# A change to a kernel

A Trainium2 kernel in raw Bass. Each change is traced through the code before it is run; then its result is given, and at the end why.

## The inputs

From the reference program:

~~~python
kernel_name = 'mk_decoder_preln_d2_seqx_r4_38a69a'
~~~

The reference program's inputs, by name, type and shape:

~~~text
x: float32 [8, 256, 256]
ctx_768: float32 [8, 256, 192]
L0_attn_Wq: float32 [4, 256, 256]
L0_attn_bq: float32 [4, 256]
L0_attn_Wk: float32 [4, 256, 256]
L0_attn_bk: float32 [4, 256]
L0_attn_Wv: float32 [4, 256, 256]
L0_attn_bv: float32 [4, 256]
L0_attn_Wo: float32 [4, 256, 256]
L0_attn_bo: float32 [4, 256]
L0_attn_W1: float32 [4, 256, 1024]
L0_attn_b1: float32 [4, 1024]
L0_attn_W2: float32 [4, 1024, 256]
L0_attn_b2: float32 [4, 256]
L0_attn_g1: float32 [4, 256]
L0_attn_be1: float32 [4, 256]
L0_attn_g2: float32 [4, 256]
L0_attn_be2: float32 [4, 256]
L0_attn_gf: float32 [256]
L0_attn_bef: float32 [256]
L0_xattn_Wv: float32 [128, 256]
L0_xattn_bv: float32 [128]
L0_xattn_Wt: float32 [128, 192]
L0_xattn_bt: float32 [128]
L0_ffn_gate_w: float32 [256, 8]
L0_ffn_w0: float32 [256, 256]
L0_ffn_b0: float32 [256]
L0_ffn_w1: float32 [256, 256]
L0_ffn_b1: float32 [256]
L1_attn_in_proj_w: float32 [1024, 256]
L1_attn_in_proj_b: float32 [1024]
L1_attn_conv_w: float32 [512, 1, 4]
L1_attn_conv_b: float32 [512]
L1_attn_x_proj_w: float32 [96, 512]
L1_attn_dt_proj_w: float32 [512, 64]
L1_attn_dt_proj_b: float32 [512]
L1_attn_out_proj_w: float32 [256, 512]
L1_attn_out_proj_b: float32 [256]
L1_attn_A_log: float32 [512, 16]
L1_attn_D: float32 [512]
L1_xattn_Wq: float32 [256, 512]
L1_xattn_Wk: float32 [192, 512]
L1_xattn_Wv: float32 [192, 512]
L1_xattn_Wo: float32 [512, 256]
L1_xattn_bo: float32 [256]
L1_ffn_Wr: float32 [256, 8]
L1_ffn_br: float32 [8]
L1_ffn_W1: float32 [8, 256, 1024]
L1_ffn_b1: float32 [8, 1024]
L1_ffn_W2: float32 [8, 1024, 256]
L1_ffn_b2: float32 [8, 256]
~~~

## The kernel

This version passes the check below. Parts that the changes do not touch are left out, as marked.

~~~python
import numpy as np
import concourse.bass as bass
from concourse import mybir
from contextlib import ExitStack
# ... lines 5 to 10 stand in the diff
P = 128
B, S, D = 8, 256, 256
N = B * S
NT = N // P
KC = D // P
PAIRS = B // 2
TT = 4
W = TT * P
L, H, HD, FF = 4, 16, 16, 1024
FM = FF // P
VA = 32
HB = P // VA
# ... lines 23 to 29 stand in the diff
QH, QD = 8, 64
QI = QH * QD
QC = QI // P
NE, EF, CAP = 8, 1024, N * 2 // 8
# ... lines 34 to 52 stand in the diff
    i = np.arange(P)
    c[:, C_ID:C_ID + P] = np.eye(P)
# ... lines 55 to 57 left out
    c[:, C_BD:C_BD + KC * P] = (i // HD)[:, None] == (np.arange(KC * P) // VA)[None, :]
    c[:, C_EVEN] = (i // HD) % 2 == 0
    c[:, C_MID] = DECAY_MID
# ... lines 61 to 67 stand in the diff
        self.eng, self.sem, self.base, self.n = eng, sem, 0, 0
    def loop(self, it, per):
# ... lines 70 to 79 left out
    def mark(self, ins):
        self.n += 1
        ins.then_inc(self.sem, 1)
        return self.base + self.n
    def passed(self, count):
        self.eng.wait_ge(self.sem, count)
    def after(self, ins):
        self.passed(self.mark(ins))
    def apart(self, ins):
        self.n += 1
        ins.then_inc(self.sem, 1)
        hold(self.eng, self.sem, self.base + self.n)
def hold(eng, sem, value):
    eng.wait_ge(sem, value)
    eng.sem_inc(HELD[0], 1)
# ... lines 95 to 121 left out
def decoder(nc, t, out):
    ctx = ExitStack()
    def sem(name):
        return ctx.enter_context(nc.semaphore(name))
    ts = bass.ts
    ARENA = 51 * 1024 + 576
    arena = ctx.enter_context(nc.sbuf_tensor("arena", [P, ARENA], F32))
# ... lines 129 to 131 left out
    const = keep(C_ALL)
    stats, mv, ve, rstd = keep(TT, 6), keep(TT, 2), keep(TT), keep(TT)
    lgall = keep(NT, 8)
    ident, tri = const[:, C_ID:C_ID + P], const[:, C_TRI:C_TRI + P]
# ... lines 136 to 143 stand in the diff
    wq, wk, wv, wo = a(KC, D), a(KC, D), a(KC, D), a(KC, D)
    w1, w2 = a(KC, FF), a(FM, D)
    qkb, qkb1 = a(2 * KC), a(2 * KC)
    b1 = a(FM)
    hbuf, hT = a(TT, D), a(KC, W)
    expq = a(2 * KC, W)
    qf, kf, kE, kO = a(KC, W), a(KC, W), a(KC, W), a(KC, W)
# ... lines 151 to 155 left out
    att, attT = a(TT, D), a(KC, W)
    xb, r1, y, yb = a(TT, D), a(TT, D), a(TT, D), a(TT, D)
# ... lines 158 to 169 stand in the diff
    cw = cols[:, 10:10 + IC * KCONV].rearrange("p (c k) -> p c k", c=IC)
    conv_b, dt_b, skip = cols[:, 26:30], cols[:, 30:34], cols[:, 34:38]
    rows2 = a(4 * D + 2 * D + NE)
    r_gf, r_bef, r_out, r_xo = (rows2[:, i * D:(i + 1) * D] for i in range(4))
    r_pair, r_r = rows2[:, 4 * D:6 * D], rows2[:, 6 * D:6 * D + NE]
    acol = a(IC, NS)
    assert a.at == ARENA and layers_top <= EARLY, (a.at, layers_top, EARLY)
    a = Arena(arena, PHASE)
    w_q, w_k, w_v, w_o = a(KC, QI), a(2, QI), a(2, QI), a(QC, D)
    xc, xn, xnT = a(TT, D), a(TT, D), a(KC, W)
    ctxT = a(2, W)
    STAGE = a.at
    vT, tT, vsq, tsq, tn, vn, dn = a(W), a(W), a(W), a(W), a(W), a(TT), a(TT, D)
    a = Arena(arena, STAGE)
    lg, gmax, gsum, cmp8, cnt2, coef = a(TT, E0), a(TT), a(TT), a(TT, E0), a(2, TT), a(2, TT)
# ... lines 185 to 195 stand in the diff
    xpad = arena[:, units_at:units_at + IC * 2 * (S + KCONV - 1)].rearrange("p (c s t) -> p c s t", c=IC, s=2)
    soft_e, soft_l, soft_d, soft_r = chunks_at(units_at), chunks_at(units_at + IC * W), dtx, chunks_at(late + 2 * NG * W)
    xr, xrT = uh[0].rearrange("p n (t d) -> p (n t) d", d=D), dA[0]
    qT, kT, vv = a(QC, W), a(QC, W), a(TT, QI)
# ... lines 200 to 202 left out
    assert a.at <= EARLY, (a.at, EARLY)
    a = Arena(arena, STAGE)
    cmp3, cnt, sel, top = a(NT, NE), a(NT, NE), a(NT, NE), [a(NT, NE) for _ in range(2)]
    picked, before, rank = a(NT, NE), a(NT, NE), a(NT, NE)
# ... lines 207 to 212 left out
    b1e, b2e = [a(EF // P) for _ in range(2)], [a(D) for _ in range(2)]
    xg, xgT, gTe, ye = [a(TT, D) for _ in range(2)], a(KC, W), a(EF // P, W), [a(TT, D) for _ in range(2)]
# ... lines 215 to 225 stand in the diff
    bvo_in, ln1_in, ln2_in = sem("bvo_in"), sem("ln1_in"), sem("ln2_in")
    dve_step, pool_step, act_step = sem("dve_step"), sem("pool_step"), sem("act_step")
# ... lines 228 to 245 left out
    vt_done, vt_ready, nrm_done, nrm_ready, dots_done = (sem(n) for n in ("vt_done", "vt_ready", "nrm_done", "nrm_ready", "dots_done"))
    gate_done, gl_ready, ge_ready, pair_done, eb_ready, sil_ready = (
# ... lines 248 to 261 stand in the diff
    logits_ready, sel_ready, rank_done, lt_ready, gexp_ready, places_ready = (
        sem(n) for n in ("logits_ready", "sel_ready", "rank_done", "lt_ready", "gexp_ready", "places_ready"))
    scattered, tr3_done, tr3_out, up3_done, gelu3_ready = (sem(n) for n in ("scattered", "tr3_done", "tr3_out", "up3_done", "gelu3_ready"))
    we_in, xg_in, down3_done, ye_ready, ye_kept = ([sem(f"{n}{j}") for j in range(2)] for n in ("we_in", "xg_in", "down3_done", "ye_ready", "ye_kept"))
    back_in, final_ready = [sem(f"back_in{p}") for p in range(PAIRS)], sem("final_ready")
    HELD[0] = sem("held")
    V_BV, V_BO, V_G1, V_BE1, V_B2, V_G2, V_BE2 = range(7)
    LAYERS_DONE = 2 * PAIRS * (L + 1)
    W2_IN, CROSS_W_IN = 16 * 13, 16 * 6
    GROUPS = PAIRS + 4 * L * PAIRS + PAIRS
# ... lines 272 to 274 left out
    def two(tile, s):
# ... lines 276 to 278 left out
    def _(sp):
        sp.dma_start(const, t["consts"]).then_inc(const_in, 16)
        for p in range(PAIRS):
            sp.dma_start(xst[:, TT * p:TT * p + TT, :],
                         t["x"][p * W:(p + 1) * W, :].rearrange("(t p) d -> p t d", p=P)).then_inc(x_in[p], 16)
        def layer_weights(l, first):
            def after(sem, per_pair):
                if not first:
                    sp.wait_ge(sem, l * PAIRS * per_pair)
# ... lines 288 to 294 left out
            sp.dma_start(vecs[:, V_BV:V_G1, :], t["rows"][l, V_BV:V_G1].partition_broadcast(P)).then_inc(bvo_in, 16)
# ... lines 296 to 298 left out
            sp.dma_start(vecs[:, V_G1:V_B2, :], t["rows"][l, V_G1:V_B2].partition_broadcast(P)).then_inc(ln1_in, 16)
# ... lines 300 to 304 left out
            if not first:
                sp.wait_ge(h_ready, 2 * PAIRS + 2 * l * PAIRS)
            sp.dma_start(vecs[:, V_B2:, :], t["rows"][l, V_B2:].partition_broadcast(P)).then_inc(ln2_in, 16)
# ... lines 308 to 316 left out
        for dst, name in ((w_dt, "ssm_dt"), (cols, "cols"), (acol, "a_log")):
            sp.dma_start(dst, t[name]).then_inc(w_in_2, 16)
        sp.dma_start(rows2, t["rows2"].partition_broadcast(P)).then_inc(w_in_2, 16)
        with sp.Fori(1, L) as l:
# ... lines 321 to 326 left out
            sp.dma_start(dst[0:CT - P, 1, :], t[name][P:CT, :]).then_inc(w_cross_in, 16)
# ... lines 328 to 337 stand in the diff
                loads = ExitStack()
                q = 0
            else:
                loads = sp.Fori(1, NE // 2)
            with loads as at:
                q = 0 if first else at
                for j in range(2):
                    if not first:
# ... lines 346 to 350 left out
                    sp.dma_start(b2e[j], t["L1_ffn_b2"][e].partition_broadcast(P)).then_inc(we_in[j], 16)
# ... lines 352 to 354 left out
        for p in range(PAIRS):
            sp.wait_ge(final_ready, TT * p + TT)
            sp.dma_start(out[p * W:(p + 1) * W, :].rearrange("(t p) d -> p t d", p=P), xst[:, TT * p:TT * p + TT, :]).then_inc(out_done, 16)
        sp.wait_ge(out_done, 16 * PAIRS)
    @block.gpsimd
    def _(pool):
        step = Steps(pool, pool_step)
# ... lines 362 to 376 left out
        def layer(n, attn, ffn, end=None):
# ... lines 378 to 395 left out
            if ffn:
                hold(pool, ln2_in, 16 * lf + 16)
                for s in range(2):
                    hold(pool, y_ready, 2 * m + s + 1)
                    nc.gpsimd.tensor_tensor(two(yb, s), two(y, s), row(V_B2, 2), ALU.add).then_inc(yb_ready, 1)
# ... lines 401 to 405 left out
        step.at(L * PAIRS * 4 + PAIRS)
# ... lines 407 to 409 left out
        def mixer(p, q):
            groups = 0 if q is None else 5 * q + 4
            step.at(groups if q is None else groups + q + 1)
            if p is not None:
                for k in range(4):
                    if k == 3:
                        half = slice(IC // 2, IC)
# ... lines 417 to 434 stand in the diff
            if q is not None:
                deviations(GROUPS + groups + (5 if p is not None else 1), 0, TT)
                hold(pool, xr_ready, q + 1)
# ... lines 438 to 441 left out
        pool.wait_ge(xf_kept, PAIRS + 1)
        for i in range(NT):
            for k in range(2):
                nc.gpsimd.indirect_dma_start(
                    out=rows_to, out_offset=bass.IndirectOffsetOnAxis(ap=into[k][:, i:i + 1], axis=0), in_=hst[:, i, :], in_offset=None,
                    bounds_check=NE * CAP - 1, oob_is_err=False).then_inc(scattered, 16)
# ... lines 448 to 451 left out
        for j in range(2):
            pool.wait_ge(ye_kept[j], 16 * (NE // 2))
        for i in range(NT):
            for k in range(2):
                nc.gpsimd.indirect_dma_start(
                    out=back[:, 2 * i + k, :], out_offset=None, in_=rows_back,
                    in_offset=bass.IndirectOffsetOnAxis(ap=outof[k][:, i:i + 1], axis=0),
                    bounds_check=NE * CAP - 1, oob_is_err=False).then_inc(back_in[i // TT], 16)
    @block.scalar
    def _(act):
        def layer(n, attn, ffn, end=None):
            m = n - 1
            def evacuate(k, dst, src):
                act.wait_ge(tr_done, 6 * n + k + 1)
                nc.scalar.copy(dst, src).then_inc(tr_out, 1)
            if attn:
                for k in range(KC):
                    evacuate(k, hT[:, k, :], pt[k][:, :])
                for j in range(2 * KC):
                    act.wait_ge(min_ready, 4 * n + j + 1)
                    nc.scalar.activation(expq[:, j, :], expq[:, j, :], ACT.Exp).then_inc(exp_ready, 1)
            if ffn:
                for s in range(2):
                    act.wait_ge(ytr_done, 2 * m + s + 1)
                    nc.scalar.copy(yT[:, :, s * S:(s + 1) * S], pt[s][:, :].rearrange("p (k t) -> p k t", k=KC)).then_inc(ytr_out, 1)
                act.wait_ge(w1_in, 32 * ffn[0] + 32)
            for half in range(2):
                if ffn:
                    for i in range(FM // 2 * half, FM // 2 * (half + 1)):
                        act.wait_ge(up_done, FM * m + i + 1)
                        nc.scalar.activation(gT[:, i, :], pa[i % 4][:, :], ACT.Gelu, bias=b1[:, i:i + 1]).then_inc(gelu_ready, 1)
# ... lines 483 to 485 left out
            def weighed(tile):
                act.wait_ge(av_done, 4 * n + tile + 1)
                nc.scalar.copy(num[tile % 2], po[tile % 2][:, :].rearrange("p (b q) -> p b q", b=H // HB)).then_inc(num_out, 1)
# ... lines 489 to 502 left out
        a_ = nc.scalar.activation
        step = Steps(act, act_step)
        act.wait_ge(w_in_2, W2_IN)
        a_(acol, acol, ACT.Exp).then_inc(a_exp, 1)
        step.enter()
        def mixer(p, q):
            def input_transposed(k):
# ... lines 510 to 535 stand in the diff
                    bank = (pt[r % 2], pa[2 + r % 2], pa[r % 4])[r // 4]
                    nc.scalar.copy((kT, vv, qT)[r // 4][:, r % 4, :], bank[:, :]).then_inc(qkv_out, 1)
            def cross(i):
                if i % 2 == 0 and 1 <= i // 2 <= 16:
# ... lines 540 to 544 left out
                    for b in range(2):
                        last = a_(pexp[u % 2][:, b, :], bank_score[:, b * S:(b + 1) * S], ACT.Exp, bias=nm[:, u % 4, b:b + 1], scale=SCALE,
                                  accum_out=sm[:, tile, h0 + 2 * b:h0 + 2 * b + 1])
                    last.then_inc(pexp_ready, 1)
                if i % 2 == 1 and 0 <= (i - 3) // 2 < 16:
# ... lines 550 to 553 left out
                    nc.scalar.copy(pT[u % 2], bank_tr[:, :].rearrange("p (b i) -> p b i", b=4)).then_inc(pT_out, 1)
                if i % 8 == 3 and i >= 11:
                    act.wait_ge(at2T_done, 4 * q + (i - 11) // 8 + 1)
                    nc.scalar.copy(at2T, bank_tr[:, :].rearrange("p (k t) -> p k t", k=QC)).then_inc(at2T_out, 1)
            if p is not None:
                step.at(ACT_STEPS * p)
                for k, (i, full, square, norm, of) in enumerate(((1, tT, tsq, tn, pa[3][:, :]), (0, vT, vsq, vn, pa[2][:, 0:TT]))):
# ... lines 561 to 563 left out
                    a_(full, pa[i][:, :], ACT.Identity, bias=sim_b[:, i:i + 1]).then_inc(vt_ready, 1)
                    a_(square, pa[i][:, :], ACT.Square, bias=sim_b[:, i:i + 1]).then_inc(vt_ready, 1)
                    act.wait_ge(nrm_done, 2 * p + k + 1)
                    a_(norm, of, ACT.Sqrt).then_inc(nrm_ready, 1)
                input_transposed(2)
                act.wait_ge(gl_ready, p + 1)
                a_(lg, lg, ACT.Exp).then_inc(ge_ready, 1)
                for i in range(TT):
                    act.wait_ge(eb_ready, TT * p + i + 1)
                    a_(eb[:, i, :], eb[:, i, :], ACT.Silu).then_inc(sil_ready, 1)
# ... lines 574 to 576 left out
                for c in range(IC):
                    act.wait_ge(in_done, 8 * p + c + 1)
                    a_(xpad[:, c, :, 3:3 + S], pa[c][:, :].rearrange("p (s t) -> p s t", s=2), ACT.Identity,
                       bias=in_b[:, c:c + 1]).then_inc(in_out, 1)
                for c in range(IC):
                    act.wait_ge(conv_ready, IC * p + c + 1)
                    a_(xs[:, c, :], xs[:, c, :], ACT.Silu).then_inc(xs_ready, 1)
                    if c < IC - 1:
                        gated(c)
# ... lines 586 to 592 stand in the diff
                    a_(soft_e[:, c, :], pa[c][:, :], ACT.Abs, bias=dt_b[:, c:c + 1]).then_inc(abs_ready, 1)
                act.wait_ge(abs_ready, IC * p + IC)
                halves = [slice(0, IC // 2), slice(IC // 2, IC)]
                for half in halves:
                    a_(soft_e[:, half], soft_e[:, half], ACT.Exp, scale=-1.0).then_inc(soft_e_ready, 1)
# ... lines 598 to 613 stand in the diff
                projected(4, 8)
                input_transposed(6)
                projected(8, 12)
            if q is not None:
                for s in range(2):
                    act.wait_ge(xrT_done, 2 * q + s + 1)
                    nc.scalar.copy(xrT[:, :, s * S:(s + 1) * S], pt[s][:, :].rearrange("p (k t) -> p k t", k=KC)).then_inc(xrT_out, 1)
        ssm_and_cross(act, mixer)
        act.wait_ge(lt_ready, 1)
        a_(gexp, gexp, ACT.Exp).then_inc(gexp_ready, 1)
        with act.Fori(0, NE // 2) as q:
            for j in range(2):
                for s in range(2):
                    act.wait_ge(tr3_done, 4 * q + 2 * j + s + 1)
                    nc.scalar.copy(xgT[:, :, s * S:(s + 1) * S], pt[s][:, :].rearrange("p (k t) -> p k t", k=KC)).then_inc(tr3_out, 1)
                act.wait_ge(we_in[j], 64 * q + 64)
                for m in range(EF // P):
                    act.wait_ge(up3_done, 16 * q + 8 * j + m + 1)
                    a_(gTe[:, m, :], pa[m % 4][:, :], ACT.Gelu, bias=b1e[j][:, m:m + 1]).then_inc(gelu3_ready, 1)
    @block.vector
    def _(dve):
        step = Steps(dve, dve_step)
# ... lines 636 to 664 left out
        def layer(n, attn, ffn, end=None):
# ... lines 666 to 675 left out
            def scaled(group, s, rows, dst, gamma):
                dve.wait_ge(rstd_ready, PAIRS + 4 * m + ended + group + 1)
# ... lines 678 to 681 left out
            if ffn:
                lf, pf = ffn
                dve.wait_ge(xb_ready, m + 1)
                dve.wait_ge(h_ready, 2 * PAIRS + 2 * m)
# ... lines 686 to 693 left out
                for s in range(2):
                    scaled(s, s, r1, y, V_G1)
                    v.tensor_tensor(two(y, s), two(y, s), row(V_BE1, 2), ALU.add).then_inc(y_ready, 1)
            if attn:
# ... lines 698 to 709 left out
                v.tensor_scalar(kE, kf, const[:, C_EVEN:C_EVEN + 1], None, ALU.mult).then_inc(keo_ready, 1)
                v.tensor_scalar(kO, kf, const[:, C_ODD:C_ODD + 1], None, ALU.mult).then_inc(keo_ready, 1)
# ... lines 712 to 723 left out
            def mask_scores(tile):
                if tile >= 2:
                    dve.wait_ge(av_done, 4 * n + tile - 1)
                for g in range(4):
                    i = 4 * tile + g
                    dve.wait_ge(sc_done, 16 * n + i + 1)
                    v.tensor_tensor(scm[:, i % 8, :, :], pa[g][:, :].rearrange("p (h q) -> p h q", h=4),
                                    tri.unsqueeze(1).broadcast_to([P, 4, P]), ALU.mult).then_inc(scm_ready, 1)
            def divide(tile):
# ... lines 733 to 736 left out
                v.tensor_tensor(att[:, tile, :].rearrange("p (h e) -> p h e", h=H), num[:, :, 0:HD],
                                den[:, tile, :].unsqueeze(2).broadcast_to([P, H, HD]), ALU.mult).then_inc(att_ready, 1)
            def ffn_residual(s):
                dve.wait_ge(down_done, 2 * m + s + 1)
                dve.wait_ge(yb_ready, 2 * m + s + 1)
                v.tensor_tensor(two(r1, s), po[s][:, :].rearrange("p (t d) -> p t d", t=2), two(yb, s), ALU.add).then_inc(down_out, 1)
                dve.wait_ge(down_out, 2 * m + s + 1)
                statistics(s, r1)
            def ffn_normalised(s):
                scaled(2 + s, s, r1, r1, V_G2)
                v.tensor_tensor(hst[:, bass.ds(pf * TT + 2 * s, 2), :], two(r1, s), row(V_BE2, 2), ALU.add).then_inc(h_ready, 1)
# ... lines 748 to 768 left out
            if end is not None:
                dve.wait_ge(w_in_2, W2_IN)
                hold(dve, h_ready, 2 * PAIRS + 2 * m + 2)
                rows_of = [hst[:, bass.ds(end * TT + i, 1), :].rearrange("p a d -> p (a d)") for i in range(TT)]
                pair = hst[:, ts(end, TT), :]
                step.after(normalise(PAIRS + 4 * m + ended + 5, 0, rows_of, rows_of))
                for gain, op in ((r_gf, ALU.mult), (r_bef, ALU.add)):
                    step.after(v.tensor_tensor(pair, pair, gain.unsqueeze(1).broadcast_to([P, TT, D]), op))
                step.after(v.tensor_tensor(xst[:, ts(end, TT), :], xst[:, ts(end, TT), :], pair, ALU.add))
            assert step.n == (ATTN_STEPS if attn else 0) + (FFN_STEPS if ffn else 0) + (END_STEPS if end is not None else 0)
        attention_and_ffn(dve, layer)
        step.at(L * PAIRS * (ATTN_STEPS + FFN_STEPS) + PAIRS * END_STEPS)
# ... lines 781 to 787 stand in the diff
        def mixer(p, q):
            step.at((SSM_STEPS * p if p is not None else SSM_STEPS * PAIRS) + (CROSS_STEPS * q if q is not None else 0))
            xct, xnt = [xc[:, i, :] for i in range(TT)], [xn[:, i, :] for i in range(TT)]
            def wide(r, n):
                return r.unsqueeze(1).broadcast_to([P, n, r.shape[1]])
# ... lines 793 to 795 left out
            def cross(i):
                if i % 2 == 0 and i // 2 < 16:
                    u = i // 2
                    dve.wait_ge(s2_done, 16 * q + u + 1)
                    step.after(v.tensor_reduce(mx[:, u % 4, :], bank_score[:, :].rearrange("p (b j) -> p b j", b=2), AX, ALU.max))
                    v.tensor_scalar(nm[:, u % 4, :], mx[:, u % 4, :], -SCALE, None, ALU.mult).then_inc(nm_ready, 1)
                if i % 8 == 0 and i >= 8:
# ... lines 803 to 805 left out
                    v.tensor_tensor(at2.rearrange("p (h d) -> p h d", h=QH), bank_av[:, :].rearrange("p (h d) -> p h d", h=QH),
                                    sm[:, tile, :].unsqueeze(2).broadcast_to([P, QH, QD]), ALU.mult).then_inc(at2_ready, 1)
                if i % 8 == 3 and i >= 11:
                    tile = (i - 11) // 8
                    row_of = xst[:, bass.ds(q * TT + tile, 1), :].rearrange("p a d -> p (a d)")
                    dve.wait_ge(wo2_done, 4 * q + tile + 1)
# ... lines 812 to 831 stand in the diff
                    hold(dve, tr2_done, TR2 * p)
# ... lines 833 to 838 left out
                for i in range(TT):
                    last = v.tensor_scalar(dn[:, i, :], tn[:, (i // 2) * S:(i // 2 + 1) * S], vn[:, i:i + 1], 1.0 / SIM_EPS, ALU.mult, ALU.min)
# ... lines 841 to 851 left out
                v.tensor_tensor(lg, gates, gmax.unsqueeze(2).broadcast_to([P, TT, E0]), ALU.subtract).then_inc(gl_ready, 1)
# ... lines 853 to 862 left out
                for i in range(TT + 1):
                    if i < TT:
                        dve.wait_ge(pair_done, TT * p + i + 1)
                        v.tensor_tensor(eb[:, i, :], (po[0], pa[1], pa[2], pa[3])[i][:, :], r_pair, ALU.add).then_inc(eb_ready, 1)
# ... lines 867 to 875 left out
                for c in range(IC):
                    dve.wait_ge(in_out, 8 * p + c + 1)
                    dst = xs[:, c, :].rearrange("p (s t) -> p s t", s=2)
                    for tap in range(KCONV):
                        at = KCONV - 1 - tap
                        src, w_tap = xpad[:, c, :, at:at + S], cw[:, c, at:at + 1]
                        if tap == 0:
                            last = v.tensor_scalar(dst, src, w_tap, conv_b[:, c:c + 1], ALU.mult, ALU.add)
                        else:
                            last = v.scalar_tensor_tensor(dst, src, w_tap, dst, ALU.mult, ALU.add)
# ... lines 886 to 900 stand in the diff
                halves = [slice(0, IC // 2), slice(IC // 2, IC)]
# ... lines 902 to 905 left out
                step.after(v.tensor_scalar(soft_r, soft_e, 0.5, -1.0, ALU.mult, ALU.add))
                for k, half in enumerate(halves):
                    dve.wait_ge(soft_u_ready, 2 * p + k + 1)
                    ins = v.scalar_tensor_tensor(soft_e[:, half], soft_d[:, half], 1.0, soft_e[:, half], ALU.subtract, ALU.subtract)
                    if k:
                        ins.then_inc(lost_ready, 1)
                    else:
                        lost = step.mark(ins)
                half = halves[0]
                step.passed(lost)
                step.after(v.tensor_tensor(soft_e[:, half], soft_e[:, half], soft_r[:, half], ALU.mult))
                step.after(v.tensor_tensor(dt[:, half], dt[:, half], soft_e[:, half], ALU.add))
                for k, half in enumerate(halves):
                    dve.wait_ge(soft_ready, 2 * p + k + 1)
                    step.after(v.scalar_tensor_tensor(soft_l[:, half], soft_d[:, half], 1.0, soft_l[:, half], ALU.is_gt, ALU.mult))
                    if k:
                        dve.wait_ge(corrected, p + 1)
# ... lines 923 to 928 stand in the diff
                elif i:
                    cross(i - 1)
            if q is not None:
                cross(UNITS - 1)
            if p is not None:
                for c in range(IC):
                    dve.wait_ge(ysum_done, UNITS * p + UNITS - IC + c + 1)
                    step.after(v.scalar_tensor_tensor(dtx[:, c, :], xs[:, c, :], skip[:, c:c + 1], pa[c][:, :], ALU.mult, ALU.add))
                    v.tensor_tensor(dtx[:, c, :], dtx[:, c, :], zs[:, c, :], ALU.mult).then_inc(yg_ready, 1)
            if q is not None:
                cross(UNITS)
# ... lines 940 to 960 left out
        dve.wait_ge(logits_ready, PAIRS)
# ... lines 962 to 973 left out
        v.tensor_tensor(gexp, lt[1], lt[0], ALU.subtract).then_inc(lt_ready, 1)
# ... lines 975 to 995 left out
        def experts_out(q, first):
            for j in range(2):
# ... lines 998 to 1000 left out
                for s in range(2):
                    dve.wait_ge(down3_done[j], 2 * q + s + 1)
                    v.tensor_tensor(two(ye[j], s), po[s][:, :].rearrange("p (t d) -> p t d", t=2),
                                    b2e[j].unsqueeze(1).broadcast_to([P, 2, D]), ALU.add).then_inc(ye_ready[j], 1)
# ... lines 1005 to 1007 left out
        dve.wait_ge(x_kept, PAIRS + 1)
        for i in range(NT):
# ... lines 1010 to 1012 left out
            v.scalar_tensor_tensor(xst[:, i, :], back[:, 2 * i + 1, :], gate[1][:, i:i + 1], xst[:, i, :], ALU.mult, ALU.add).then_inc(final_ready, 1)
    @block.tensor
    def _(pe):
        mm = nc.tensor.matmul
# ... lines 1017 to 1168 left out
        def mixer(p, q):
            def input_transposed(k, n):
                pe.wait_ge(xn_ready, XN * p + n)
                for s in range(2):
                    if k:
                        pe.wait_ge(tr2_out, TR2 * p + k + s - 1)
                    for c in range(KC):
                        for i in range(2):
# ... lines 1177 to 1187 stand in the diff
                for n in range(NG):
                    last = mm(pa[c][:, :], ident, uh[i % len(uh)][:, n, :], start=g == 0 and n == 0, stop=g == NS // NG - 1 and n == NG - 1)
                last.then_inc(ysum_done, 1)
            def scores2(u):
# ... lines 1192 to 1196 left out
                for b in range(2):
                    last = mm(bank_score[:, b * S:(b + 1) * S], qT[ts(e, QD), 2 * j + b, ts(tile, P)],
# ... lines 1199 to 1260 left out
            if p is not None:
# ... lines 1262 to 1265 left out
                mm(pa[1][:, :], w_st[0:CT - P, 1, :], ctxT[0:CT - P, 1, :], start=False, stop=True).then_inc(vt_done, 1)
                pe.wait_ge(vt_ready, 4 * p + 2)
                mm(pa[3][:, :], ones, tsq, start=True, stop=True).then_inc(nrm_done, 1)
# ... lines 1269 to 1290 left out
                for m in range(2 * IC):
# ... lines 1292 to 1296 left out
                    for c in range(KC):
                        last = mm(bank[:, :], w_in[:, c, ts(m, P)], xnT[:, c, :], start=c == 0, stop=c == KC - 1)
                    last.then_inc(in_done, 1)
                    for c in ((0,), (1,), (2, 3), ())[m - IC] if m >= IC else ():
                        if c == 0:
                            pe.wait_ge(in_out, 8 * p + 1)
                        pe.wait_ge(xs_ready, IC * p + c + 1)
# ... lines 1304 to 1328 stand in the diff
                    state_sum(i - 1)
                if q is not None:
                    cross(i)
            if p is not None:
# ... lines 1333 to 1335 left out
                for s in range(2):
                    for i in range(2):
                        for c in range(IC):
                            last = mm(pa[s][:, ts(i, D)], dtx[:, c, ts(2 * s + i, P)], w_out[:, c, :], start=c == 0, stop=c == IC - 1)
# ... lines 1340 to 1371 left out
        mm(pa[1][:, 0:NT * NE], ones, flat_sel, start=True, stop=True).then_inc(rank_done, 1)
# ... lines 1373 to 1403 left out
def host_arrays(inputs):
    f = {k: np.asarray(a) for k, a in inputs.items()}
    c = np.ascontiguousarray
    rows = [f["L0_attn_" + n] for n in ("bv", "bo", "g1", "be1", "b2", "g2", "be2")]
    cols = lambda a: a.reshape(L, -1, P).transpose(0, 2, 1)
    arrays = {
        "consts": shape_constants(),
        "x": f["x"].reshape(N, D),
        "rows": np.stack(rows, 1),
        "qk_bias": np.concatenate([cols(f["L0_attn_bq"]), cols(f["L0_attn_bk"])], 2),
        "b1_cols": cols(f["L0_attn_b1"]),
    }
    arrays["b1e_cols"] = f["L1_ffn_b1"].reshape(NE, EF // P, P).transpose(0, 2, 1)
# ... lines 1417 to 1420 left out
    chunks = lambda a: a.reshape(-1, P).T
    arrays |= {
# ... lines 1423 to 1429 stand in the diff
            chunks(f["L0_xattn_bv"]), chunks(f["L0_xattn_bt"]), chunks(f["L1_attn_in_proj_b"]),
            f["L1_attn_conv_w"].reshape(IC, P, KCONV).transpose(1, 0, 2).reshape(P, -1),
            chunks(f["L1_attn_conv_b"]), chunks(f["L1_attn_dt_proj_b"]), chunks(f["L1_attn_D"])], 1),
        "rows2": np.concatenate([f["L0_attn_gf"], f["L0_attn_bef"], f["L1_attn_out_proj_b"], f["L1_xattn_bo"],
# ... lines 1434 to 1448 left out
~~~

## The check

Each version is built for the chip and then run in the instruction-level simulator with its race detector on. The run must end, and the outputs must be finite and agree with the reference within bounds. A version can fail by a data race, a semaphore race, a deadlock, NaN or inf, wrong values, a read of memory that it has not written, or a refusal by the build. The simulator fills memory that was never written with NaN and refuses most reads of bytes that still belong to an earlier tile.

## Change 1, to the kernel above

~~~diff
--- before.py
+++ after.py
@@ -5,6 +5,7 @@
 F32 = mybir.dt.float32
 BF16 = mybir.dt.bfloat16
 I32 = mybir.dt.int32
+I16 = mybir.dt.int16
 ALU = mybir.AluOpType
 ACT = mybir.ActivationFunctionType
 AX = mybir.AxisListType.X
@@ -23,7 +24,7 @@
 LN_EPS, ATT_EPS = 1e-5, 1e-6
 HX, CT, E0 = 128, 192, 8
 DI, NS, DTR, KCONV = 512, 16, 64, 4
-PARTS, BC = 3, 2 * NS
+BC = 2 * NS
 IC = DI // P
 NG = 2
 UNITS = NS // NG * IC
@@ -34,19 +35,18 @@
 SIM_EPS = 1e-8
 NORM_MIN = 1e-30
 DECAY_TOP = 1.0 - 2.0 ** -15
-DECAY_MID = DECAY_TOP + 2.0 ** -16 - 2.0 ** -24
-DECAY_GRID = 384.0
+DECAY_STEPS = 2.0 ** 15
+DECAY_MID = DECAY_STEPS - 0.5 - 2.0 ** -9
 SCALE = QD ** -0.5
 ATTN_STEPS, FFN_STEPS = 9, 12
 END_STEPS = 5
-SSM_STEPS, CROSS_STEPS = 91, 22
-ACT_STEPS = UNITS
+SSM_STEPS, CROSS_STEPS = 55, 22
+ACT_STEPS = 2 * UNITS
 CROSS_SLOTS = 36
 C_ID, C_TRI, C_STRICT, C_ONES, C_BD = 0, 128, 256, 384, 512
 C_EVEN = C_BD + KC * P
 C_ODD, C_MHALF, C_SLOT = C_EVEN + 1, C_EVEN + 2, C_EVEN + 6
-C_ROW = C_SLOT + 8
-C_MID = C_ROW + BC
+C_MID = C_SLOT + 8
 C_ALL = C_MID + 1
 def shape_constants():
     c = np.zeros((P, C_ALL), np.float32)
@@ -61,7 +61,6 @@
     c[:, C_ODD] = (i // HD) % 2 == 1
     c[:, C_MHALF:C_MHALF + 4] = -0.5
     c[:, C_SLOT:C_SLOT + 8] = 512.0 * np.arange(8)
-    c[:, C_ROW:C_ROW + BC] = (i % BC)[:, None] == np.arange(BC)[None, :]
     return c
 class Steps:
     def __init__(self, eng, sem):
@@ -136,8 +135,6 @@
     strict, ones = const[:, C_STRICT:C_STRICT + P], const[:, C_ONES:C_ONES + P]
     mhalf, slot0 = const[:, C_MHALF:C_MHALF + TT], const[:, C_SLOT:C_SLOT + 8]
     head_mask = const[:, C_BD:C_BD + KC * P]
-    bc_parts = ctx.enter_context(nc.sbuf_tensor("bc_parts", [PARTS * BC, W], BF16))
-    row_of_bc = ctx.enter_context(nc.sbuf_tensor("row_of_bc", [PARTS * BC, BC], BF16))
     PHASE = keep.at
     a = Arena(arena, PHASE)
     vecs = a(7, D)
@@ -158,12 +155,12 @@
     yT, gT = a(KC, W), a(FM, W)
     zero = gT[:, 0:4, :].rearrange("p m t -> p (m t)")
     layers_top = a.at
-    EARLY = ARENA - (4 * HX + KC * E0 + KC * 2 * D + KC * 2 * DI + IC * (DTR + PARTS * BC) + DI + IC * D + KC * NE
+    EARLY = ARENA - (4 * HX + KC * E0 + KC * 2 * D + KC * 2 * DI + IC * (DTR + BC) + DI + IC * D + KC * NE
                      + 2 + 2 * IC + IC * KCONV + 3 * IC + 6 * D + NE + IC * NS)
     a = Arena(arena, EARLY)
     w_sv, w_st = a(KC, HX), a(2, HX)
     w_gate, w_pair = a(KC, E0), a(KC, 2 * D)
-    w_in, w_xp, w_dt, w_out = a(KC, 2 * DI), a(IC, DTR + PARTS * BC), a(DI, rows=DTR), a(IC, D)
+    w_in, w_xp, w_dt, w_out = a(KC, 2 * DI), a(IC, DTR + BC), a(DI, rows=DTR), a(IC, D)
     w_r = a(KC, NE)
     cols = a(2 + 2 * IC + IC * KCONV + 3 * IC)
     sim_b, in_b = cols[:, 0:2], cols[:, 2:2 + 2 * IC]
@@ -185,11 +182,14 @@
     eb = a(TT, 2 * D)
     a = Arena(arena, STAGE)
     zs, xs, dt, dtx = a(IC, W), a(IC, W), a(IC, W), a(IC, W)
-    dtr, bc = a(W, rows=DTR), a(W, rows=PARTS * BC)
+    dtr, bc = a(W), a(W, rows=BC)
+    steps16 = dtr.bitcast(I16).rearrange("p (n t) -> p n t", n=NG)
+    dtr = dtr[0:DTR, :]
     late = a.at
     Bs, Cs = zip(*((a(NG, W), a(NG, W)) for _ in range(2)))
     units_at = a.at
     dA, uh = [a(NG, W) for _ in range(2)], [a(NG, W) for _ in range(2)]
+    dA.append(a(NG, W))
     uh.append(xn.rearrange("p t d -> p (t d)").rearrange("p (n t) -> p n t", n=NG))
     def chunks_at(at):
         return arena[:, at:at + IC * W].rearrange("p (c t) -> p c t", c=IC)
@@ -215,11 +215,12 @@
     back = arena[:, weights_at:weights_at + 2 * NT * D].rearrange("p (i d) -> p i d", d=D)
     assert a.at <= ARENA, a.at
     rows_to = nc.dram_tensor("rows_to_experts", (NE * CAP, D), F32, kind="Internal").ap()
+    bc_rows = nc.dram_tensor("bc_rows", (PAIRS, BC, W), F32, kind="Internal").ap()
     rows_back = nc.dram_tensor("rows_from_experts", (NE * CAP, D), F32, kind="Internal").ap()
     pa = [ctx.enter_context(nc.psum_tensor(f"pa{i}", [P, 512], F32)) for i in range(4)]
     pt = [ctx.enter_context(nc.psum_tensor(f"pt{i}", [P, 512], F32)) for i in range(2)]
     po = [ctx.enter_context(nc.psum_tensor(f"po{i}", [P, 512], F32)) for i in range(2)]
-    bank_row, bank_score, bank_tr, bank_av = pt[0], pt[1], po[0], po[1]
+    bank_score, bank_tr, bank_av = pt[1], po[0], po[1]
     gate_banks = (po[0], po[1], pa[1], po[0])
     const_in, x_in = sem("const_in"), [sem(f"x_in{p}") for p in range(PAIRS)]
     qkv_w_in, wo_in, w1_in, w2_in = sem("qkv_w_in"), sem("wo_in"), sem("w1_in"), sem("w2_in")
@@ -248,14 +249,15 @@
         sem(n) for n in ("gate_done", "gl_ready", "ge_ready", "pair_done", "eb_ready", "sil_ready"))
     in_done, in_out, conv_ready, xs_ready, xp_done, xp_out = (
         sem(n) for n in ("in_done", "in_out", "conv_ready", "xs_ready", "xp_done", "xp_out"))
-    dtp_done, soft_ready, dt_ready, bc_done, bc_out = (sem(n) for n in ("dtp_done", "soft_ready", "dt_ready", "bc_done", "bc_out"))
+    dtp_done, soft_ready, dt_ready, bc_kept = (sem(n) for n in ("dtp_done", "soft_ready", "dt_ready", "bc_kept"))
+    rows_in, starts_ready = [sem(f"rows_in{j}") for j in range(2)], sem("starts_ready")
     da_ready, scan_done, hc_ready, ysum_done, yg_ready, proj_done = (
         sem(n) for n in ("da_ready", "scan_done", "hc_ready", "ysum_done", "yg_ready", "proj_done"))
     qkv_done, qkv_out, s2_done, nm_ready, pexp_ready = (sem(n) for n in ("qkv_done", "qkv_out", "s2_done", "nm_ready", "pexp_ready"))
     pT_done, pT_out, av2_done, at2_ready, wo2_done = (sem(n) for n in ("pT_done", "pT_out", "av2_done", "at2_ready", "wo2_done"))
     route_done, wo2_out = sem("route_done"), sem("wo2_out")
-    lost_ready, corrected, start_ready = sem("lost_ready"), sem("corrected"), sem("start_ready")
-    u_ready, dtx_ready, bc_split, sel_row_ready = sem("u_ready"), sem("dtx_ready"), sem("bc_split"), sem("sel_row_ready")
+    lost_ready, corrected = sem("lost_ready"), sem("corrected")
+    u_ready, dtx_ready = sem("u_ready"), sem("dtx_ready")
     at2T_done, at2T_out = sem("at2T_done"), sem("at2T_out")
     xr_ready, xrT_done, xrT_out = sem("xr_ready"), sem("xrT_done"), sem("xrT_out")
     soft_e_ready, soft_u_ready, abs_ready, relu_ready = sem("soft_e_ready"), sem("soft_u_ready"), sem("abs_ready"), sem("relu_ready")
@@ -328,10 +330,24 @@
         def context(p):
             sp.dma_start(ctxT[:, 0, :], t["ctxT"][0:P, ts(p, W)]).then_inc(ctx_in, 16)
             sp.dma_start(ctxT[0:CT - P, 1, :], t["ctxT"][P:CT, ts(p, W)]).then_inc(ctx_in, 16)
+        def spread_rows(p):
+            sp.wait_ge(xp_out, 2 * p + 2)
+            sp.dma_start(bc_rows[p], bc).then_inc(bc_kept, 16)
+            sp.wait_ge(bc_kept, 16 * p + 16)
+            for g in range(NS // NG):
+                if g == 1:
+                    sp.wait_ge(lost_ready, p + 1)
+                    sp.wait_ge(corrected, p + 1)
+                if g >= 2:
+                    sp.wait_ge(hc_ready, UNITS * p + IC * (g - 1))
+                for first, tile in ((0, Bs[g % 2]), (NS, Cs[g % 2])):
+                    sp.dma_start(tile, bc_rows[p, first + g * NG:first + g * NG + NG, :].partition_broadcast(P)).then_inc(rows_in[g % 2], 16)
         context(0)
+        spread_rows(0)
         with sp.Fori(1, PAIRS) as p:
             sp.wait_ge(qkv_done, 12 * p - 4)
             context(p)
+            spread_rows(p)
         sp.wait_ge(logits_ready, PAIRS)
         for first in (True, False):
             if first:
@@ -417,18 +433,9 @@
                         hold(pool, lost_ready, p + 1)
                         step.apart(nc.gpsimd.tensor_tensor(soft_e[:, half], soft_e[:, half], soft_r[:, half], ALU.mult))
                         nc.gpsimd.tensor_tensor(dt[:, half], dt[:, half], soft_e[:, half], ALU.add).then_inc(corrected, 1)
-                        for i in range(UNITS):
-                            g, c = i // IC, i % IC
-                            hold(pool, da_ready, UNITS * p + i + 1)
-                            nc.gpsimd.memset(dA[i % 2].rearrange("p n (s t) -> p (n s) t", s=2)[:, :, 0], DECAY_TOP).then_inc(start_ready, 1)
-                            if i >= len(uh):
-                                hold(pool, ysum_done, UNITS * p + i - len(uh) + 1)
-                            if i in (0, 1):
-                                hold(pool, dtx_ready, 2 * p + 1 + i)
-                            if c == 0:
-                                hold(pool, bc_out, 32 * p + 2 * NG * (g + 1))
-                            nc.gpsimd.tensor_tensor(uh[i % len(uh)], dtx[:, c, :].unsqueeze(1).broadcast_to([P, NG, W]), Bs[g % 2],
-                                                    ALU.mult).then_inc(u_ready, 1)
+                        hold(pool, dt_ready, 2 * p + 2)
+                        for one in dA:
+                            nc.gpsimd.memset(one.rearrange("p n (s t) -> p (n s) t", s=2)[:, :, 0], 0.0).then_inc(starts_ready, 1)
                     deviations(GROUPS + groups + k + 1, 0, TT)
                 hold(pool, xc_ready, p + 1)
                 nc.gpsimd.tensor_copy(xst[:, ts(p, TT), :], xc).then_inc(x_kept, 1)
@@ -510,26 +517,29 @@
                 for s in range(2):
                     act.wait_ge(tr2_done, TR2 * p + k + s + 1)
                     nc.scalar.copy(xnT[:, :, s * S:(s + 1) * S], pt[s][:, :].rearrange("p (k t) -> p k t", k=KC)).then_inc(tr2_out, 1)
-            def row_copied(g, k):
-                act.wait_ge(bc_done, 32 * p + 2 * NG * g + k + 1)
-                if k == 0 and g >= 2:
-                    act.wait_ge(hc_ready, UNITS * p + IC * (g - 1))
-                nc.scalar.copy((Bs, Cs)[k % 2][g % 2][:, k // 2, :], bank_row[:, :]).then_inc(bc_out, 1)
             def gated(c):
                 act.wait_ge(in_done, 8 * p + IC + c + 1)
                 a_(zs[:, c, :], gate_banks[c][:, :], ACT.Silu, bias=in_b[:, IC + c:IC + c + 1]).then_inc(in_out, 1)
-            def decay(i):
+            def past_start(tile):
+                return tile.rearrange("p n (s t) -> p (n s) t", s=2)[:, :, 1:]
+            def decay_exp(i):
                 g, c = i // IC, i % IC
                 if i < IC:
                     act.wait_ge(dt_ready, 2 * p + 1 + i // 2)
                 if i == 1:
                     act.wait_ge(corrected, p + 1)
-                if i >= 2:
-                    act.wait_ge(scan_done, UNITS * p + i - 1)
+                if i >= len(dA):
+                    act.wait_ge(scan_done, UNITS * p + i - len(dA) + 1)
                 for n in range(NG):
-                    last = a_(dA[i % 2][:, n, :], dt[:, c, :], ACT.Exp, scale=acol[:, c, NG * g + n:NG * g + n + 1])
-                step.after(last)
-                a_(dA[i % 2], dA[i % 2], ACT.Relu, scale=-1.0, bias=const[:, C_MID:C_MID + 1]).then_inc(da_ready, 1)
+                    last = a_(past_start(dA[i % len(dA)])[:, 2 * n:2 * n + 2, :], dt[:, c, :].rearrange("p (s t) -> p s t", s=2)[:, :, 1:],
+                              ACT.Exp, scale=acol[:, c, NG * g + n:NG * g + n + 1])
+                return step.mark(last)
+            def decay_steps(i, exped):
+                step.passed(exped)
+                return step.mark(a_(past_start(steps16), past_start(dA[i % len(dA)]), ACT.Relu, scale=-DECAY_STEPS, bias=const[:, C_MID:C_MID + 1]))
+            def decay_value(i, stepped):
+                step.passed(stepped)
+                a_(past_start(dA[i % len(dA)]), past_start(steps16), ACT.Copy, scale=-1.0 / DECAY_STEPS, bias=DECAY_TOP).then_inc(da_ready, 1)
             def projected(first, end):
                 for r in range(first, end):
                     act.wait_ge(qkv_done, 12 * p + r + 1)
@@ -586,7 +596,7 @@
                 act.wait_ge(xp_done, 2 * p + 1)
                 nc.scalar.copy(dtr, pa[0][0:DTR, :]).then_inc(xp_out, 1)
                 act.wait_ge(xp_done, 2 * p + 2)
-                nc.scalar.copy(bc_parts[:, :], pt[1][0:PARTS * BC, :]).then_inc(xp_out, 1)
+                nc.scalar.copy(bc, pt[1][0:BC, :]).then_inc(xp_out, 1)
                 gated(IC - 1)
                 for c in range(IC):
                     act.wait_ge(dtp_done, IC * p + c + 1)
@@ -598,16 +608,16 @@
                 for k, half in enumerate(halves):
                     act.wait_ge(soft_u_ready, 2 * p + k + 1)
                     a_(soft_l[:, half], soft_d[:, half], ACT.Ln).then_inc(soft_ready, 1)
-                for k in range(2 * NG):
-                    row_copied(0, k)
+                stepped = decay_steps(0, decay_exp(0))
             for i in range(CROSS_SLOTS):
                 if p is not None and i == UNITS + 2:
                     projected(0, 4)
                 if p is not None and i < UNITS:
-                    decay(i)
-                j = i - 1
-                if p is not None and 0 <= j < UNITS - IC:
-                    row_copied(j // IC + 1, j % IC)
+                    if i + 1 < UNITS:
+                        exped = decay_exp(i + 1)
+                    decay_value(i, stepped)
+                    if i + 1 < UNITS:
+                        stepped = decay_steps(i + 1, exped)
                 if q is not None:
                     cross(i)
             if p is not None:
@@ -781,7 +791,6 @@
         dve.wait_ge(w_in_2, W2_IN)
         dve.wait_ge(a_exp, 1)
         dve.wait_ge(h_ready, LAYERS_DONE)
-        v.tensor_copy(row_of_bc[:, :], const[0:PARTS * BC, C_ROW:C_ROW + BC]).then_inc(sel_row_ready, 1)
         v.tensor_scalar(acol, acol, -1.0, None, ALU.mult).then_inc(a_ready, 1)
         dve.wait_ge(a_ready, 1)
         step.enter()
@@ -812,20 +821,25 @@
                     if tile == 0:
                         dve.wait_ge(x_kept, q + 2)
                     v.tensor_tensor(row_of, bank_score[:, 0:D], row_of, ALU.add).then_inc(wo2_out, 1)
+            def drive(i):
+                g, c = i // IC, i % IC
+                if c == 0:
+                    dve.wait_ge(rows_in[g % 2], 32 * (4 * p + g // 2 + 1))
+                if i >= len(uh):
+                    dve.wait_ge(ysum_done, UNITS * p + i - len(uh) + 1)
+                v.tensor_tensor(uh[i % len(uh)], dtx[:, c, :].unsqueeze(1).broadcast_to([P, NG, W]), Bs[g % 2], ALU.mult).then_inc(u_ready, 1)
             def unit(i):
                 g, c = i // IC, i % IC
-                decay, h = dA[i % 2], uh[i % len(uh)]
+                decay, h = dA[i % len(dA)], uh[i % len(uh)]
                 flat = "p n t -> p (n t)"
-                dve.wait_ge(start_ready, UNITS * p + i + 1)
-                floored = step.mark(v.tensor_scalar(decay, decay, DECAY_GRID, DECAY_GRID + DECAY_TOP, ALU.add, ALU.subtract))
+                dve.wait_ge(da_ready, UNITS * p + i + 1)
+                dve.wait_ge(u_ready, UNITS * p + i + 1)
+                v.tensor_tensor_scan(h.rearrange(flat), decay.rearrange(flat), h.rearrange(flat), 0.0, ALU.mult, ALU.add).then_inc(scan_done, 1)
                 if q is not None and i:
                     cross(i - 1)
-                step.passed(floored)
-                dve.wait_ge(u_ready, UNITS * p + i + 1)
-                v.tensor_tensor_scan(h.rearrange(flat), decay.rearrange(flat), h.rearrange(flat), 0.0, ALU.mult, ALU.add).then_inc(scan_done, 1)
+                if i + 1 < UNITS:
+                    drive(i + 1)
                 dve.wait_ge(scan_done, UNITS * p + i + 1)
-                if c == 0:
-                    dve.wait_ge(bc_out, 32 * p + 2 * NG * (g + 1))
                 v.tensor_tensor(h, h, Cs[g % 2], ALU.mult).then_inc(hc_ready, 1)
             if p is not None:
                 if q is not None:
@@ -886,15 +900,6 @@
                         if tap < KCONV - 1:
                             step.after(last)
                     last.then_inc(conv_ready, 1)
-                dve.wait_ge(xp_out, 2 * p + 2)
-                step.after(v.tensor_tensor(bc, pt[1][0:PARTS * BC, :], bc_parts[:, :], ALU.subtract))
-                for k in range(1, PARTS):
-                    last = v.tensor_copy(bc_parts[ts(k, BC), :], bc[ts(k, BC), :])
-                step.after(last)
-                step.after(v.tensor_tensor(bc[ts(2, BC), :], bc[ts(2, BC), :], bc_parts[ts(2, BC), :], ALU.subtract))
-                step.after(v.tensor_copy(bc_parts[ts(2, BC), :], bc[ts(2, BC), :]))
-                odd = bc_parts[:, :].rearrange("r (t two) -> r t two", two=2)[:, :, 1]
-                v.tensor_scalar(odd, odd, -1.0, None, ALU.mult).then_inc(bc_split, 1)
                 for c in range(IC):
                     dve.wait_ge(abs_ready, IC * p + c + 1)
                     v.tensor_scalar(dt[:, c, :], pa[c][:, :], dt_b[:, c:c + 1], 0.0, ALU.add, ALU.max).then_inc(relu_ready, 1)
@@ -923,6 +928,10 @@
                     v.tensor_tensor(dt[:, half], dt[:, half], soft_l[:, half], ALU.add).then_inc(dt_ready, 1)
                     dve.wait_ge(dt_ready, 2 * p + k + 1)
                     v.tensor_tensor(dtx[:, half], dt[:, half], xs[:, half], ALU.mult).then_inc(dtx_ready, 1)
+            if p is not None:
+                dve.wait_ge(dtx_ready, 2 * p + 2)
+                dve.wait_ge(starts_ready, len(dA) * (p + 1))
+                drive(0)
             for i in range(UNITS):
                 if p is not None:
                     unit(i)
@@ -1177,11 +1186,6 @@
                             last = transposed(pt[s][:, ts(2 * c + i, P)], xn[:, 2 * s + i, ts(c, P)])
                     last.then_inc(tr2_done, 1)
                 pe.wait_ge(tr2_out, TR2 * p + k + 2)
-            def row_spread(g, k):
-                if g or k:
-                    pe.wait_ge(bc_out, 32 * p + 2 * NG * g + k)
-                r = k % 2 * NS + g * NG + k // 2
-                mm(bank_row[:, :], row_of_bc[:, r:r + 1].broadcast_to([PARTS * BC, P]), bc_parts[:, :], start=True, stop=True).then_inc(bc_done, 1)
             def state_sum(i):
                 g, c = i // IC, i % IC
                 pe.wait_ge(hc_ready, UNITS * p + i + 1)
@@ -1304,25 +1308,16 @@
                         to_dt = mm(pa[0][0:DTR, :], w_xp[:, c, 0:DTR], xs[:, c, :], start=c == 0, stop=c == IC - 1)
                         if c == IC - 1:
                             to_dt.then_inc(xp_done, 1)
-                        to_bc = mm(pt[1][0:PARTS * BC, :], w_xp[:, c, DTR:], xs[:, c, :], start=c == 0, stop=c == IC - 1)
+                        to_bc = mm(pt[1][0:BC, :], w_xp[:, c, DTR:], xs[:, c, :], start=c == 0, stop=c == IC - 1)
                         if c == IC - 1:
                             to_bc.then_inc(xp_done, 1)
                 pe.wait_ge(xp_out, 2 * p + 1)
                 pe.wait_ge(in_out, 8 * p + 7)
                 for c in range(IC):
                     mm(pa[c][:, :], w_dt[:, ts(c, P)], dtr, start=True, stop=True).then_inc(dtp_done, 1)
-                pe.wait_ge(bc_split, p + 1)
-                pe.wait_ge(sel_row_ready, 1)
-                for k in range(2 * NG):
-                    row_spread(0, k)
                 pe.wait_ge(soft_e_ready, 2 * p + 2)
                 pe.wait_ge(relu_ready, IC * p + IC)
-            if p is not None:
-                row_spread(1, 0)
             for i in range(UNITS + 1):
-                j = i + 1
-                if p is not None and j < UNITS - IC:
-                    row_spread(j // IC + 1, j % IC)
                 if q is not None:
                     cross_scores(i)
                 if p is not None and i:
@@ -1423,7 +1418,7 @@
         "ctxT": f["ctx_768"].reshape(N, CT).T,
         "sim_wv": f["L0_xattn_Wv"].T, "sim_wt": f["L0_xattn_Wt"].T,
         "gate": f["L0_ffn_gate_w"], "pair_w": np.concatenate([f["L0_ffn_w0"].T, f["L0_ffn_w1"].T], 1),
-        "ssm_in": f["L1_attn_in_proj_w"].T, "ssm_xp": np.concatenate([f["L1_attn_x_proj_w"].T] + 2 * [f["L1_attn_x_proj_w"][DTR:].T], 1), "ssm_dt": f["L1_attn_dt_proj_w"].T,
+        "ssm_in": f["L1_attn_in_proj_w"].T, "ssm_xp": f["L1_attn_x_proj_w"].T, "ssm_dt": f["L1_attn_dt_proj_w"].T,
         "ssm_out": f["L1_attn_out_proj_w"].T,
         "a_log": f["L1_attn_A_log"].reshape(IC, P, NS).transpose(1, 0, 2),
         "cols": np.concatenate([
~~~

### Trace

1. The hunks in order.
- Constants: I16; PARTS goes; DECAY_STEPS = 2^15; new DECAY_MID; SSM_STEPS 91→55; ACT_STEPS 32→64; C_ROW goes.
- Buffers: bc_parts and row_of_bc go; w_xp shrinks; dtr becomes a(W) with an int16 view steps16; a third dA; DRAM bc_rows; bank_row goes.
- Semaphores: bc_kept, rows_in[2] and starts_ready come; bc_done, bc_out, start_ready, bc_split and sel_row_ready go.
- SP: spread_rows stores bc to DRAM and loads it, broadcast, into Bs/Cs.
- Pool: the unit loop goes, and one memset per dA comes in.
- ACT: decay splits into exp, steps and value; bc is copied directly.
- DVE: drive(i) writes uh; the floor and split code go.
- PE: row_spread goes; the bc matmul covers 32 rows. Host: ssm_xp is unreplicated.

2. Step counts. UNITS = 32. DVE loses 32 `floored` marks and 4 `step.after` calls in the split block: 91 − 36 = 55. ACT marks once in decay_exp and once in decay_steps for each of i = 0..31: 64. Both match their constants.

3. Decay arithmetic. Old: relu(MID − e) + 384 rounds to 2^-15, and subtracting 384 + TOP gives −(TOP − r); odd columns of B and C were negated to compensate. New: x = 32767.5 − 2^-9 − 32768e, stored as int16 (at most 32767), then TOP − n/32768, which is positive. The odd negation is gone as well, so the signs agree. Under round-to-nearest the grid is the same. The Trainium skill does not say how ACT rounds into int16; a truncation would shift a decay by at most one step of 2^-15.

4. Shapes. W = 512 fp32 becomes 1024 int16, viewed as [P, 2, 512]. past_start gives [P, 4, 255] for both tiles; in decay_exp the slice 2n:2n+2 is [P, 2, 255] against dt's [P, 2, 255]. They match. Column 0 of each sequence comes from Pool's memset to 0.0, and `dve.wait_ge(starts_ready, len(dA) * (p + 1))` closes its read: 3, then 6.

5. Does steps16 overwrite dtr while PE reads it? ACT waits `dtp_done` for all four c before Abs, and decay_steps(0) comes after that. Closed.

6. dA reuse. i = 3 waits scan_done 32p + 1, the scan of unit 0, which read dA[0]. i = 31 waits 32p + 29, unit 28, and 31 % 3 = 28 % 3 = 1. Correct. dA[0] and dA[1] are soft_e: i = 0 follows dt_ready 2p + 1, i = 1 also waits corrected, i = 2 waits dt_ready 2p + 2. Pool's memsets touch only column 0, after dt_ready 2p + 2.

7. uh reuse. drive(3) waits ysum_done 32p + 1, and drive(31) waits 32p + 29. PE's state_sum(i − 1) supplies these after hc_ready, and unit i issues drive(i + 1) before its own hc_ready, needing only ysum of unit i − 2. No cycle.

8. PSUM pt[1]. Removing `pe.wait_ge(bc_split, p + 1)` drops a guard on the bc bank before cross scores write bank_score. PE still waits `soft_e_ready` 2p + 2, which ACT raises after its bc copy; ACT's queue is strict FIFO. The DVE read of pt[1] is gone. Closed.

9. rows_in counts. Each g adds two DMAs of 16, so 32. drive at g = 0 waits 32(4p + 1), at g = 7 it waits rows_in[1] ≥ 32(4p + 4). Loads for g + 2 wait hc_ready 32p + 4(g + 1), after g's tiles were awaited and used; for g = 2 that is 32p + 4. Only one g per parity is in flight. Store to load in DRAM is ordered by `sp.wait_ge(bc_kept, 16 * p + 16)`.

10. First write of Bs[1]/Cs[1]. The allocation order is Bs[0], Cs[0], Bs[1], Cs[1], 1024 words each, starting at `late`. `soft_r` = chunks_at(late + 2 * NG * W) = late + 2048, so soft_r chunks 0–1 are Bs[1] and chunks 2–3 are Cs[1]. Which readers of soft_r exist, and do SP's waits cover them? For g == 1 SP waits `lost_ready` p + 1 and `corrected` p + 1.
- Half 1 (Cs[1]): Pool's multiply by soft_r[:, half] is followed by a hold on its step, then the add that increments corrected. Covered.
- Half 0 (Bs[1]): DVE issues the half-0 subtract (`lost = step.mark(ins)`), then the half-1 subtract with `ins.then_inc(lost_ready, 1)`, then `step.passed(lost)`, and only then `v.tensor_tensor(soft_e[:, half], soft_e[:, half], soft_r[:, half], ALU.mult)`. lost_ready is raised before this read.

11. Could corrected imply that read anyway? Pool's chain is `hold(pool, lost_ready, p + 1)`, multiply half 1, add half 1, increment corrected. No wait there depends on DVE's half-0 multiply; the lines between are all printed. SP's other waits before g = 1 are xp_out, bc_kept and context's, all earlier. DVE's waits on `corrected` concern DVE, not SP. So DMA into Bs[1] and DVE's read of the same 1024 words are unordered in pair 0, and again for each p.

12. How was it ordered before? ACT's row_copied(1, 0) came after decay(1), which followed a dt_ready wait; DVE raises dt_ready after the half-0 multiply through step.after. The new SP path has no dt_ready wait. Pool's two ops may take longer than DVE's one, so the data may well come out right, but timing is no ordering.

13. Bs[0]/Cs[0] for p ≥ 1. The load waits xp_out 2p + 2, which needs the new xs from DVE, after the previous pair's units in DVE's program. Ordered through conv_ready and xs_ready.

14. Space. The third dA adds 1024 words below EARLY, and EARLY rises by 4 × 64 = 256. The keep and cross buffers are partly left out, so the total cannot be formed. The removed bf16 tensors free more than 1 KiB outside the arena.

15. Legality. ACT Copy takes immediate scale and bias on SBUF int16; DMA touches only SBUF and DRAM; Pool touches no PSUM. Nothing printed is against a rule.

16. Weighing. Counts, shapes and signs hold. The one open access pair is the g = 1 load into Bs[1] against DVE's half-0 read of soft_r. It is missing on every schedule as an ordering, so a race detector should report it in the first pair. The unseen space total is a lesser risk. The forecast is a data race.

Verdict before the run: it fails with a data race (chance of passing: 14 in 100).

### Result

The version failed with a data race.

~~~text
RaceCondition: Single-core race (core 0)
WRITE(arena) without proper synchronization with prior op READ(arena) which is DVE instruction #1537, but this WRITE is only synchronized with DVE instructions through #1536. The current op is SDMA packets on HWDGE queue of SP (qSPDynamicHW) engines 0,1,2,3,4,5,6,7,8,9,10,11,12,13,14,15 (#77 on engine 0).
Prior Instruction I-4338 : DVE TensorTensor wait:S[dve_step]>=406 out=[dt.float32@arena_set+30647:[[52800, 128], [1, 1024]]] in=[dt.float32@arena_set+30647:[[52800, 128], [1, 1024]], dt.float32@arena_set+28599:[[52800, 128], [1, 1024]]] op=AluOpType.mult  update:S[dve_step]++1
Current Instruction I-169 :  SP DMACopy wait:S[corrected]>=1 out=[dt.float32@arena_set+28599:[[52800, 128], [1, 1024]]] in=[dt.float32@bc_rows_set+1024:[[0, 128], [1, 1024]]] queue=qSPDynamicHW mode=Copy oob_is_err=True cce_op=AluOpType.bypass single_packet=False ant_dge_precooked=True  update:S[rows_in1]+=16
~~~

## Trying a fix

Step 10 found this pair, and step 12 the missing `dt_ready` order. The write at +28599 is the g = 1 load into Bs[1]; the prior read, the second input of DVE #1537, is soft_r half 0. `lost_ready` precedes that multiply, while `dt_ready` 2p + 1 follows its completed step.

~~~diff
--- before.py
+++ after.py
@@ -337,5 +337,5 @@
             for g in range(NS // NG):
                 if g == 1:
-                    sp.wait_ge(lost_ready, p + 1)
+                    sp.wait_ge(dt_ready, 2 * p + 1)
                     sp.wait_ge(corrected, p + 1)
                 if g >= 2:
~~~

DVE raises `dt_ready` 2p + 1 only after `step.after` has passed its half-0 multiply, so Bs[1] is free. `corrected` still covers Pool's half-1 multiply and Cs[1]. No cycle arises, because neither signal needs the g = 1 rows, and no step count or space total changes. The later `dt_ready` increment is ordered after the counted one. What remains is a hidden fault: an alias in a left-out line, int16 rounding, or Pool's column-0 memsets beside ACT's writes. Chance of passing: 72 in 100.

The patched version failed with a data race.

~~~text
RaceCondition: Single-core race (core 0)
WRITE(arena) without proper synchronization with prior op READ(arena) which is Activation instruction #430, but this WRITE is only synchronized with Activation instructions through #429.
Prior Instruction I-1628 : ACT Activation wait:S[act_step]>=2 out=[dt.float32@arena_set+30648:[[52800, 128], [256, 4], [1, 255]]] in=[dt.int16@arena_set+51055:[[105600, 128], [256, 4], [1, 255]], 0.999969482421875, -0.000030517578125, 0] func=ActivationFunctionType.Copy  update:S[da_ready]++1
Current Instruction I-1630 : ACT Activation wait:S[act_step]>=3 out=[dt.int16@arena_set+51055:[[105600, 128], [256, 4], [1, 255]]] in=[dt.float32@arena_set+31672:[[52800, 128], [256, 4], [1, 255]], dt.float32@arena_set+8974:[[52800, 128], [1, 1]], -32768, 0] func=ActivationFunctionType.Relu  update:S[act_step]++1
~~~

### A second try, on top of the first

The first fault is gone; this is another one that it hid. ACT #430, I-1628, is `decay_value(0)`: it reads steps16 at +51055, writes dA[0] and raises `da_ready`. I-1630 is `decay_steps(1)`: it reads dA[1] and writes the same steps16, but waits only for `act_step` 3, the mark of `decay_exp(1)`. That exp is issued before `decay_value(0)`, so its mark says nothing of the read. The change set this off by giving all units one int16 buffer: the loop runs exp(i + 1), value(i), steps(i + 1). The same gap stands at every later i. `decay_steps(i)` has to wait until value(i − 1) has completed, which is `da_ready` 32p + i. Waiting inside `decay_steps` covers all units, adds no mark, and is already met at i = 0, where the count names the previous pair's last value.

~~~diff
--- before.py
+++ after.py
@@ -537,4 +537,5 @@
             def decay_steps(i, exped):
                 step.passed(exped)
+                act.wait_ge(da_ready, UNITS * p + i)
                 return step.mark(a_(past_start(steps16), past_start(dA[i % len(dA)]), ACT.Relu, scale=-DECAY_STEPS, bias=const[:, C_MID:C_MID + 1]))
             def decay_value(i, stepped):
~~~

The wait on `da_ready` 32p + i completes the read of steps16 before it is written again. ACT itself issued value(i − 1) earlier, so no cycle arises, and the 64 marks stay. The other reuses recount well: dA waits on `scan_done`, uh on `ysum_done`, and Bs and Cs on `hc_ready`. Left are a hidden alias in pair 1 or the cross phase, and the int16 rounding, which could still give wrong values. Chance of passing: 74 in 100.

The patched version passed the check.

The patched version passed, which bears out both waits together; neither was tested alone in a passing run, and no chip ran it. Each adds an ordering that a message reports as missing. The second wait gives up any overlap of `decay_value(i - 1)` with `decay_steps(i)`, which a second int16 buffer could keep. The try's "the count names the previous pair's last value" is false in pair 0, where the count is 0.

## Why change 1 failed

The first rule comes from the message: a write must be synchronized past every earlier compute instruction that reads those bytes, and a semaphore raised before a read says nothing of that read. Before the change, ACT itself filled `Bs[1]` after a wait on `dt_ready`.

The second fault falls under the same rule within one engine: issue order alone does not let a later compute instruction overwrite what an earlier one still reads. Before the change there was no `steps16`; the Relu worked in place on `dA[i % 2]`, behind `scan_done` from `i` = 2 on.

The Trainium skill's architecture page calls unsynchronized concurrent access to the same memory a real hazard. Whether a chip would be harmed by the first fault is unclear (not run): the multiply has Pool's two operations plus the DMA latency to finish in, but a late one would read B rows in place of `soft_r`. For the second fault no run shows harm on a chip either; the evidence is the checker's message.

The trace in hindsight. Steps 10 to 12 decided the first fault, with the right buffers and the right missing wait.

Step 3 is false in "TOP − n/32768, which is positive": at n = 32767 it is 32767/32768 − 32767/32768 = 0, so the value is only non-negative. The conclusion about signs stands, and the patched version's values agreed with the reference within the bounds.

Step 13 leans on `conv_ready` and `xs_ready`. The build produced a program, which settles step 14's space doubt and leaves nothing refused under step 15.

Step 16 is false in "The one open access pair". The trace never asked whether `decay_steps(i + 1)` may overwrite the single `steps16` while `decay_value(i)` reads it. The first message did not report that pair; the run of the first try did, and the patched version closes it.

To carry over. When a buffer is reloaded or reused, list every reader of each part and check that the waits or explicit drains before the write together cover the completion of each of them, also when reader and writer share an engine; here one reader was issued just after the increment that the DMA waited for, and another just after the step that ACT waited for.
